# A change to a kernel

A Trainium2 kernel in raw Bass. Each change is traced through the code before it is run; then its result is given, and at the end why.

## The inputs

From the reference program:

~~~python
kernel_name = 'mk_seq_preln_d2_jaxref_r4_a28b4e'
~~~

The reference program's inputs, by name, type and shape:

~~~text
L0_attn_x: float32 [8, 512, 256]
L0_attn_Wqkv: float32 [768, 256]
L0_attn_bqkv: float32 [768]
L0_attn_Wproj: float32 [256, 256]
L0_attn_bproj: float32 [256]
L0_ffn_gate_w: float32 [256, 8]
L0_ffn_w1: float32 [8, 256, 1024]
L0_ffn_b1: float32 [8, 1024]
L0_ffn_w2: float32 [8, 1024, 256]
L0_ffn_b2: float32 [8, 256]
L1_attn_W_Q: float32 [16, 256, 1]
L1_attn_W_K: float32 [16, 256, 1]
L1_attn_W_V: float32 [16, 256, 64]
L1_attn_W_O: float32 [256, 64, 16]
L1_attn_ln1_w: float32 [256]
L1_attn_ln1_b: float32 [256]
L1_attn_ln2_w: float32 [256]
L1_attn_ln2_b: float32 [256]
L1_attn_W1: float32 [256, 1024]
L1_attn_b1: float32 [1024]
L1_attn_W2: float32 [1024, 256]
L1_attn_b2: float32 [256]
L1_ffn_router_w: float32 [256, 64]
L1_ffn_router_b: float32 [64]
L1_ffn_w1: float32 [64, 256, 64]
L1_ffn_b1: float32 [64, 64]
L1_ffn_w2: float32 [64, 64, 256]
L1_ffn_b2: float32 [64, 256]
L1_ffn_sw1: float32 [2, 256, 512]
L1_ffn_sb1: float32 [2, 512]
L1_ffn_sw2: float32 [2, 512, 256]
L1_ffn_sb2: float32 [2, 256]
~~~

## The kernel

This version passes the check below. Parts that the changes do not touch are left out, as marked.

~~~python
from contextlib import ExitStack
import numpy as np
import concourse.bass as bass
from concourse import mybir
F32 = mybir.dt.float32
F32R = mybir.dt.float32r
BF16 = mybir.dt.bfloat16
I32 = mybir.dt.int32
U32 = mybir.dt.uint32
ALU = mybir.AluOpType
ACT = mybir.ActivationFunctionType
AX = mybir.AxisListType
P = 128
B, S, D = 8, 512, 256
TOKENS = B * S
NT = TOKENS // P
TB = S // P
KC = D // P
# ... lines 19 to 25 left out
        self.sem = ctx.enter_context(nc.semaphore(name))
        self.name, self.per_turn, self.base, self.n = name, per_turn, base, 0
    def tick(self, amount=1):
        self.n += amount
        return amount
    def at(self, count, turn=None):
        return (0 if turn is None else turn * self.per_turn) + (self.base + count)
    def close(self):
        assert self.per_turn in (0, self.n), (self.name, self.n)
# ... lines 35 to 50 left out
def attention0_phase(nc, g, t):
    W3 = 3 * D
    with ExitStack() as ctx:
# ... lines 54 to 57 left out
        def sig(name, per_turn=0):
            return Signal(ctx, nc, "a0_" + name, per_turn)
# ... lines 60 to 65 left out
        HALF = P // 2
# ... lines 67 to 128 left out
        xT_done, xT_hi, xT_lo = sig("xT_done", KC), sig("xT_hi", KC), sig("xT_lo", KC)
# ... lines 130 to 177 left out
        def _(sp):
# ... lines 179 to 189 left out
            for j in range(2):
                rows = slice(j * HALF, (j + 1) * HALF)
                for u in range(2):
                    cut = slice(u * HALF, (u + 1) * HALF)
# ... lines 194 to 225 left out
        def _(dve):
# ... lines 227 to 265 left out
            def low_parts(s, k):
                for c in range(KC):
                    dve.wait_ge(xT_hi.sem, xT_hi.at(c + 1, s))
                    dve.tensor_tensor(xnT_lo[:, c, :], ring[k][:, c * S:(c + 1) * S], xnT_hi[:, c, :],
                                      ALU.subtract).then_inc(xT_lo.sem, xT_lo.tick())
            def biased(s, m, n, k):
                dve.wait_ge(qkv_done.sem, qkv_done.at(n + 1, s))
                dve.tensor_tensor(qk[:, n].rearrange("p q h d -> p (q h d)"), ring[k][:, 0:2 * D],
                                  bias_qkv[:, 0:2 * D],
                                  ALU.add).then_inc(qkv_taken.sem, qkv_taken.tick())
                dve.tensor_tensor(v_heads[m][:, n, :, 0:DH0], ring[k][:, 2 * D:W3].rearrange("p (h d) -> p h d", h=H0),
                                  bias_qkv[:, 2 * D:W3].rearrange("p (h d) -> p h d",
                                                                  h=H0), ALU.add).then_inc(qkv_taken.sem, qkv_taken.tick())
            def prepare():
# ... lines 280 to 283 left out
                free = att[:, :, :, :].rearrange("p (a q) h d -> p a q h d", a=2)
# ... lines 285 to 288 left out
            def low_att(s, k):
                for c in range(KC):
                    dve.wait_ge(attT_hi.sem, attT_hi.at(c + 1, s))
                    dve.tensor_tensor(xnT_lo[:, c, :], ring[k][:, c * S:(c + 1) * S], xnT_hi[:, c, :],
                                      ALU.subtract).then_inc(attT_lo.sem, attT_lo.tick())
            def add_proj(s, k):
                dve.wait_ge(bias_added.sem, bias_added.at(TB, s))
                for n in range(TB):
                    dve.wait_ge(proj_done.sem, proj_done.at(n // 2 * 2 + 2, s))
                    dve.tensor_tensor(g.x[:, s * TB + n, :], g.x[:, s * TB + n, :], tokens(k, n), ALU.add).then_inc(proj_added.sem,
                            proj_added.tick())
            def body(s, m, before, more):
                if more:
                    norm(s + 1)
                for what, r in ORDER:
# ... lines 304 to 318 left out
                    if what == "a2":
# ... lines 320 to 324 left out
                        dve.scalar_tensor_tensor(out=at[:, :, :, 1], in0=top[r % 2][:, :, :], scalar=-1.0,
                                                 in1=at[:, :, :,
                                                        0], op0=ALU.mult, op1=ALU.subtract).then_inc(max_ready.sem, max_ready.tick())
# ... lines 328 to 344 left out
        def _(act):
            def high_parts(s, k):
                for c in range(KC):
                    act.wait_ge(xT_done.sem, xT_done.at(c + 1, s))
                    act.activation(xnT_hi[:, c, :], ring[k][:, c * S:(c + 1) * S], ACT.Copy).then_inc(xT_hi.sem, xT_hi.tick())
# ... lines 350 to 380 left out
        def _(pe):
            def split_product(out, pairs):
                ops = [(l[a], r_[b]) for l, r_ in pairs for a, b in ((0, 0), (0, 1), (1, 0))]
# ... lines 384 to 393 left out
            def project(s, n, k):
                if n == 0:
                    pe.wait_ge(xT_lo.sem, xT_lo.at(KC, s))
# ... lines 397 to 414 left out
            def prepare():
                pe.wait_ge(w_split.sem, w_split.at(SPLITS))
                transpose_tokens(0, 0)
                for n in range(TB):
                    if n == 2:
                        pe.wait_ge(xT_lo.sem, xT_lo.at(KC, 0))
# ... lines 421 to 424 left out
            def wait_taken(what, r, s):
# ... lines 426 to 431 left out
                if what == "x":
                    pe.wait_ge(xT_lo.sem, xT_lo.at(KC, s + 1))
# ... lines 434 to 443 left out
            def body(s, m, before, more):
                pe.wait_ge(stacked.sem, stacked.at(2 * TB, s))
                absent = (() if before else ("t", "y")) + (() if more else ("x", "p"))
                for what, r in ORDER:
# ... lines 448 to 485 left out
                    elif what in ("a0", "a1", "a2"):
                        pe.wait_ge(evac.sem, evac.at(r + 1, s))
                        for tb, at in A_TILES[int(what[1])]:
                            diag = at + tb * P
                            for j in range(2):
                                rows = slice(j * HALF, (j + 1) * HALF)
                                pe.matmul(banks(k)[:, j, at:at + (tb + 1) * P], kq_T[rows, q_at(r), tb * P:(tb + 1) * P],
                                          kq_T[rows, k_at(r), 0:(tb + 1) * P], start=True, stop=False)
                            for u, cut in ((0, slice(0, P)), (1, slice(HALF, P))):
                                for j in range(2):
                                    rows = slice(j * HALF, (j + 1) * HALF)
                                    last = pe.matmul(banks(k)[:, j, diag + cut.start:diag + cut.stop], half_eye[rows, u, :],
                                                     mask_ts[rows, u, cut], start=False, stop=(u == 1))
                        last.then_inc(scores.sem, scores.tick())
                    elif what in ("b0", "b1", "b2"):
                        if what == "b0":
                            pe.wait_ge(max_evac.sem, max_evac.at(r + 1, s))
                        for sblk, at in B_TILES[int(what[1])]:
                            for j in range(2):
                                rows = slice(j * HALF, (j + 1) * HALF)
                                pe.matmul(banks(k)[:, j, at:at + S - sblk * P], kq_T[rows, k_at(r), sblk * P:(sblk + 1) * P],
                                          qT_max[r % 2][rows, sblk * P:S], start=True, stop=False)
                            for u, cut in ((0, slice(0, HALF)), (1, slice(0, P))):
                                for j in range(2):
                                    rows = slice(j * HALF, (j + 1) * HALF)
                                    last = pe.matmul(banks(k)[:, j, at + cut.start:at + cut.stop], half_eye[rows, u, :],
                                                     mask_st[rows, u, cut], start=False, stop=(u == 1))
                        last.then_inc(shifted.sem, shifted.tick())
                    elif what in ("v0", "v1", "v2", "v3"):
                        group, sblk = r // 2, int(what[1])
                        if sblk == 0:
# ... lines 517 to 519 left out
                            elif before:
# ... lines 521 to 525 left out
                                             probs[pair % 3][:, j, PROBS_AT[sblk]:PROBS_AT[sblk] + S - sblk * P],
                                             start=(sblk == 0), stop=(sblk == TB - 1))
                        if sblk == TB - 1:
                            last.then_inc(heads_done.sem, heads_done.tick())
                    elif what == "o":
                        pe.wait_ge(heads_out.sem, heads_out.at(r // 2 + 1, s))
                        for n in range(TB):
                            last = pe.transpose(pT[:, n * P:(n + 1) * P], heads_T[:, n * P:(n + 1) * P], g.ident[:, :])
                        last.then_inc(heads_turned.sem, heads_turned.tick())
            def finish():
                pe.wait_ge(probs_ready.sem, probs_ready.at(3 * PAIRS, B - 1))
                transpose_att(B - 1, 0)
                project_att(B - 1, 1)
            turns(pe, prepare, body, finish)
E0, F0 = 8, 1024
# ... lines 541 to 547 stand in the diff
    with ExitStack() as ctx:
        def sb(name, shape, dt=F32):
            return ctx.enter_context(nc.sbuf_tensor("r0_" + name, shape, dt))
        def sig(name, per_turn=0, base=0):
            return Signal(ctx, nc, "r0_" + name, per_turn, base)
        gate_raw = sb("gate_raw", [P, KC, E0])
        gate_hi, gate_lo = sb("gate_hi", [P, KC, E0], F32R), sb("gate_lo", [P, KC, E0], F32R)
        tri_raw, tri, ones = sb("tri_raw", [P, P]), sb("tri", [P, P], BF16), sb("ones", [P, P], BF16)
        expert_ids, slot_ids = sb("expert_ids", [P, NT, E0]), sb("slot_ids", [1, MAPPED, E0])
        stats, mv = sb("stats", [P, NT, 6]), sb("mv", [P, NT, 2])
        var, rstd, newton, half, three_halves = (sb(n_, [P, NT]) for n_ in ("var", "rstd", "newton", "half", "three_halves"))
        yT_hi, yT_lo = ([sb(f"yT_{part}{q}", [P, KC, S], F32R) for q in range(2)] for part in ("hi", "lo"))
        y_now = [sb(f"y_now{q}", [P, TB, D]) for q in range(2)]
        masked = sb("masked", [P, NT, E0])
        y_kept = sig("y_kept", 2, 2)
        logits = sb("logits", [P, NT, E0])
        A, C = sb("A", [P, NT, E0]), sb("C", [P, NT, E0])
        pick = [sb(f"pick{k}", [P, NT, E0]) for k in range(2)]
        best = [sb(f"best{k}", [P, NT]) for k in range(2)]
        first = sb("first", [P, NT])
        both = [sb(f"both{k}", [P, NT, E0], BF16) for k in range(3)]
        rank = sb("rank", [P, NT, E0])
        count, slots, slots_i = sb("count", [P, E0]), sb("slots", [P, E0]), sb("slots_i", [P, E0], I32)
        upto, base, one8 = sb("upto", [P, E0]), sb("base", [P, E0]), sb("one8", [P, E0])
# ... lines 572 to 578 left out
        y_ready, transposed, hi_ready, lo_ready = sig("y_ready", 2 * TB), sig("transposed", 2 * KC), sig("hi_ready",
# ... lines 580 to 615 left out
        def _(dve):
# ... lines 617 to 626 left out
            dve.tensor_scalar(var[:, :], mv[:, :, 1], EPS, None, ALU.add).then_inc(stat_step.sem, stat_step.tick())
# ... lines 628 to 636 left out
            dve.tensor_tensor(gate_lo[:, :, :], gate_raw[:, :, :], gate_hi[:, :, :], ALU.subtract).then_inc(split.sem,
# ... lines 638 to 640 left out
            with dve.Fori(0, B // 2) as i:
                for q in range(2):
                    dve.wait_ge(y_kept.sem, y_kept.at(q - 1, i))
                    for n in range(TB):
                        at = (i * 2 + q) * TB + n
                        dve.tensor_scalar(y_now[q][:, n, :], g.x[:, at, :], mv[:, bass.ds(at, 1), 0], rstd[:, bass.ds(at, 1)],
                                          ALU.subtract, ALU.mult).then_inc(y_ready.sem, y_ready.tick())
                for q in range(2):
                    for c in range(KC):
                        dve.wait_ge(hi_ready.sem, hi_ready.at(q * KC + c + 1, i))
                        dve.tensor_tensor(yT_lo[q][:, c, :], yT_ps[q][:, c * S:(c + 1) * S], yT_hi[q][:, c, :],
                                          ALU.subtract).then_inc(lo_ready.sem, lo_ready.tick())
# ... lines 653 to 660 left out
            for k in range(2):
# ... lines 662 to 666 left out
                dve.scalar_tensor_tensor(out=C[:, :, :], in0=expert_ids[:, :, :], scalar=float(-E0), in1=A[:, :, :],
                                         op0=ALU.add, op1=ALU.mult).then_inc(route_step.sem, route_step.tick())
# ... lines 669 to 671 left out
                dve.tensor_scalar(first[:, :], first[:, :], float(E0), None, ALU.add).then_inc(route_step.sem,
# ... lines 673 to 677 left out
                if k == 0:
                    dve.tensor_scalar(A[:, :, :], pick[0][:, :, :], -2.0 * HUGE, HUGE, ALU.mult,
                                      ALU.add).then_inc(route_step.sem, route_step.tick())
# ... lines 681 to 685 left out
            dve.tensor_tensor(first[:, :], best[1][:, :], best[0][:, :], ALU.subtract).then_inc(exp_step.sem, exp_step.tick())
            dve.wait_ge(exp_step.sem, exp_step.at(exp_step.n))
            dve.tensor_tensor(both[0][:, :, :], pick[0][:, :, :], pick[1][:, :, :], ALU.add).then_inc(route_step.sem,
# ... lines 689 to 691 left out
            while hop < NT:
                dst = both[1 + k % 2]
                dve.tensor_copy(dst[:, 0:hop, :], src[:, 0:hop, :]).then_inc(route_step.sem, route_step.tick())
                dve.tensor_tensor(dst[:, hop:NT, :], src[:, hop:NT, :], src[:, 0:NT - hop, :],
                                  ALU.add).then_inc(route_step.sem, route_step.tick())
# ... lines 697 to 705 left out
            dve.tensor_copy(count[:, :], count_ps[:, 0:E0]).then_inc(route_step.sem, route_step.tick())
            dve.wait_ge(route_step.sem, route_step.at(route_step.n))
            dve.tensor_scalar(slots_i[:, :], count[:, :], float(SLOT_TOKENS - 1), None, ALU.add).then_inc(route_step.sem,
# ... lines 709 to 715 left out
            dve.tensor_tensor_scan(upto[:, :], one8[:, :], slots[:, :], 0.0, ALU.mult, ALU.add).then_inc(route_step.sem,
                    route_step.tick())
            dve.wait_ge(route_step.sem, route_step.at(route_step.n))
            dve.tensor_tensor(base[:, :], upto[:, :], slots[:, :], ALU.subtract).then_inc(route_step.sem, route_step.tick())
            dve.wait_ge(route_step.sem, route_step.at(route_step.n))
            dve.tensor_scalar(base[:, :], base[:, :], float(SLOT_TOKENS), None, ALU.mult).then_inc(route_step.sem,
                    route_step.tick())
            dve.wait_ge(route_step.sem, route_step.at(route_step.n))
            dve.tensor_tensor(rank[:, :, :], rank[:, :, :], base[:, :].unsqueeze(1).broadcast_to([P, NT, E0]),
                              ALU.add).then_inc(route_step.sem, route_step.tick())
            dve.wait_ge(route_step.sem, route_step.at(route_step.n))
            for k in range(2):
# ... lines 728 to 730 left out
                dve.tensor_reduce(row_f[:, :], A[:, :, :], AX.X, ALU.add).then_inc(route_step.sem, route_step.tick())
# ... lines 732 to 738 left out
            dve.tensor_reduce(over[:, :], o[:, :, :], AX.X, ALU.add).then_inc(route_step.sem, route_step.tick())
            dve.wait_ge(route_step.sem, route_step.at(route_step.n))
            dve.tensor_scalar(over[:, :], over[:, :], float(E0 - 1), None, ALU.min).then_inc(route_step.sem, route_step.tick())
# ... lines 742 to 745 left out
            dve.tensor_scalar(first[:, :], g.share[1][:, :], 1.0, None, ALU.add).then_inc(route_step.sem, route_step.tick())
# ... lines 747 to 753 left out
        def _(act):
            with act.Fori(0, B // 2) as i:
# ... lines 756 to 760 left out
                for q in range(2):
                    act.wait_ge(y_ready.sem, y_ready.at((q + 1) * TB, i))
                    act.activation(g.y[:, bass.ds((i * 2 + q) * TB, TB), :], y_now[q][:, :, :],
# ... lines 764 to 767 left out
        def _(pe):
            pe.wait_ge(split.sem, split.at(5))
            with pe.Fori(0, B // 2) as i:
                for q in range(2):
                    pe.wait_ge(y_ready.sem, y_ready.at((q + 1) * TB, i))
# ... lines 773 to 777 left out
                for q in range(2):
                    pe.wait_ge(lo_ready.sem, lo_ready.at((q + 1) * KC, i))
                    for n in range(TB):
                        cols = slice(n * P, (n + 1) * P)
                        ops = [(a[:, c, cols], b_[:, c, :]) for c in range(KC)
                               for a, b_ in ((yT_hi[q], gate_hi), (yT_hi[q], gate_lo), (yT_lo[q], gate_hi))]
                        for m, (l, r_) in enumerate(ops):
                            last = pe.matmul(lg_ps[q][:, n * E0:(n + 1) * E0], l, r_, start=(m == 0), stop=(m == len(ops) - 1))
                    last.then_inc(logits_done.sem, logits_done.tick())
            pe.wait_ge(picked.sem, picked.at(1))
            pe.matmul(rank_ps[:, 0:NT * E0], tri[:, :], both[0][:, :, :].rearrange("p n e -> p (n e)"), start=True, stop=False)
            total = g.total
            pe.matmul(rank_ps[:, E0:NT * E0], ones[:, :], total[:, 0:NT - 1, :].rearrange("p n e -> p (n e)"), start=False,
                      stop=True)
            pe.matmul(count_ps[:, 0:E0], ones[:, :], total[:, NT - 1, :], start=True, stop=True).then_inc(ranked.sem,
                    ranked.tick())
def experts0_phase(nc, g, t):
    with ExitStack() as ctx:
        def sb(name, shape, dt=F32):
            return ctx.enter_context(nc.sbuf_tensor("e0_" + name, shape, dt))
        def sig(name, per_turn=0, base=0):
            return Signal(ctx, nc, "e0_" + name, per_turn, base)
        w1, w2 = sb("w1", [P, KC, F0]), sb("w2", [P, FC0, D])
        w1_parts = [[sb(f"w1_{part}{k}", [P, KC, F0], F32R) for part in ("hi", "lo")] for k in range(2)]
        w2_parts = [[sb(f"w2_{part}{k}", [P, FC0, D], F32R) for part in ("hi", "lo")] for k in range(2)]
        b1, b2 = [sb(f"b1_{k}", [P, FC0]) for k in range(2)], [sb(f"b2_{k}", [P, D]) for k in range(2)]
        xs = [sb(f"xs{k}", [P, ST, D]) for k in range(2)]
        xT_hi, xT_lo = (sb(f"xT_{part}", [P, KC, SLOT_TOKENS], F32R) for part in ("hi", "lo"))
        h = sb("h", [P, FC0, SLOT_TOKENS])
        h_parts = [sb(f"h_{part}", [P, FC0, SLOT_TOKENS], F32R) for part in ("hi", "lo")]
        ys = [sb(f"ys{k}", [P, ST, D]) for k in range(2)]
        x_ps = ctx.enter_context(nc.psum_tensor("e0_x_ps", [P, KC * SLOT_TOKENS], F32))
# ... lines 810 to 820 stand in the diff
        h_hi, h_lo = sig("h_hi", 2 * BANKS, BANKS), sig("h_lo", 2 * BANKS, BANKS)
        y_done, y_ready = sig("y_done", 2, 1), sig("y_ready", 2 * ST, ST)
        stored = [sig(f"stored{k}", 16, 16) for k in range(2)]
        block = ctx.enter_context(nc.Block())
        rows_in = t["sorted_x"].rearrange("(s n p) d -> s p n d", p=P, n=ST)
# ... lines 826 to 837 stand in the diff
            sp.dma_start(w2[:, :, :], t["w2_0"][bass.ds(e, 1)].rearrange("o (c p) d -> p (o c) d",
                                                                         p=P)).then_inc(w2_loaded.sem, 16)
        def transpose_x(pe, kn):
            for c in range(KC):
                for n in range(ST):
                    at = c * SLOT_TOKENS + n * P
                    last = pe.transpose(x_ps[:, at:at + P], xs[kn][:, n, c * P:(c + 1) * P], g.ident[:, :])
            last.then_inc(x_transposed.sem, 1)
        flat = lambda ap: ap.rearrange("p c t -> p (c t)")
        @block.sync
        def _(sp):
            load(sp, 0, 0, lambda what: None)
# ... lines 850 to 862 stand in the diff
        def _(pool):
            for k in range(2):
                pool.dma_start(t["sorted_y"][SLOTS * SLOT_TOKENS + k * P:SLOTS * SLOT_TOKENS + (k + 1) * P, :],
                               g.x[:, 0, :]).then_inc(stored[k].sem, stored[k].base)
# ... lines 867 to 884 stand in the diff
                dve.memset(g.scratch[:, k:k + 1], 0.0).then_inc(sem.sem, sem.base)
            dve.memset(g.scratch[:, 8:9], 0.0).then_inc(x_transposed.sem, 1)
# ... lines 887 to 987 stand in the diff
F1 = 1024
FC1 = F1 // P
COS_EPS = 1e-6
def attention1_phase(nc, g, t):
    with ExitStack() as ctx:
        def sb(name, shape, dt=F32):
            return ctx.enter_context(nc.sbuf_tensor("a1_" + name, shape, dt))
        def ps(name):
            return ctx.enter_context(nc.psum_tensor("a1_" + name, [P, S], F32))
        def sig(name, per_turn=0, base=0):
            return Signal(ctx, nc, "a1_" + name, per_turn, base)
        QUAD = 32
        ROWS = QUAD + H1
        parts = lambda name, shape: [sb(f"{name}_{part}", shape, F32R) for part in ("hi", "lo")]
        wqk, wv, wo = parts("wqk", [P, KC, 2, ROWS]), parts("wv", [P, KC, HD1]), parts("wo", [P, HC, D])
        w1, w2 = parts("w1", [P, KC, F1]), parts("w2", [P, FC1, D])
        scale1, shift1, scale2, shift2 = (sb(n_, [P, KC]) for n_ in ("scale1", "shift1", "scale2", "shift2"))
        b1 = sb("b1", [P, FC1])
# ... lines 1006 to 1029 left out
        hidden = [running_hidden[:, 2 + m, :] for m in range(2)]
# ... lines 1031 to 1033 left out
        v_ps, run_ps, h_ps = [ps("v0_ps"), ps("v1_ps")], ps("run_ps"), ps("h_ps")
# ... lines 1035 to 1113 left out
        def _(pool):
# ... lines 1115 to 1128 left out
            def residual(s):
                for n in range(TB):
                    pool.wait_ge(mixed_ready.sem, mixed_ready.at(n + 1, s))
                    pool.tensor_tensor(g.x[:, s * TB + n, :], g.x[:, s * TB + n, :], mixed[:, n, :],
                                       ALU.add).then_inc(x_plus.sem, x_plus.tick())
            for n in range(STAGES):
                s, c, done, u = n // HC, n % HC, n - 1, n - BACK
                if 0 <= u < CHUNKS:
                    pool.wait_ge(hid_hi.sem, hid_hi.at(u + 1))
                    pool.tensor_tensor(hidden_parts[:, u % 2, 1, :], hidden[u % 2][:, :], hidden_parts[:, u % 2, 0, :],
                                       ALU.subtract).then_inc(hid_lo.sem, hid_lo.tick())
                if c == 2 and live(s - 1):
                    residual(s - 1)
                if 0 <= done < CHUNKS:
# ... lines 1143 to 1145 left out
                    pool.tensor_tensor(heads[done % 2][:, :], weighted[:, done % 2, 0, :], weighted[:, done % 2, 1, :],
                                       ALU.add).then_inc(heads_ready.sem, heads_ready.tick())
                    pool.wait_ge(heads_hi.sem, heads_hi.at(done + 1))
                    pool.tensor_tensor(head_parts[:, done % 2, 1, :], heads[done % 2][:, :], head_parts[:, done % 2, 0, :],
                                       ALU.subtract).then_inc(heads_lo.sem, heads_lo.tick())
# ... lines 1151 to 1153 left out
        def _(dve):
# ... lines 1155 to 1165 left out
            def low_weights(pieces):
                for m in pieces:
                    _, _, c, n = BIG[m]
                    dve.wait_ge(piece_hi.sem, piece_hi.at(m + 1))
                    dve.tensor_tensor(part_of(m, 1), raw(m, c, n), part_of(m, 0), ALU.subtract).then_inc(split.sem, split.tick())
            PIECES_AT = {8: (0, 1), 14: (2,), 20: (3,), 26: (4,)}
            for n in range(NT):
                dve.wait_ge(gathered[n % RING].sem, gathered[n % RING].at(32 * (n // RING + 1)))
                for k in range(2):
                    dve.scalar_tensor_tensor(out=g.x[:, n, :], in0=got(n, k), scalar=g.share[k][:, n:n + 1],
                                             in1=g.x[:, n, :], op0=ALU.mult, op1=ALU.add).then_inc(combined.sem, combined.tick())
# ... lines 1177 to 1184 left out
            dve.tensor_scalar(var[:, 0, :], mv[:, :, 1], EPS, None, ALU.add).then_inc(stat_step.sem, stat_step.tick())
            dve.tensor_scalar(var[:, 1, :], mv[:, :, 1], 1.0 + EPS, EPS * EPS, ALU.mult, ALU.add).then_inc(stat_step.sem, stat_step.tick())
# ... lines 1187 to 1193 left out
            for k in range(2):
                dve.tensor_tensor(b2_rows[QUAD:QUAD + 1, k, :], b2_raw[:, :], b2_rows[0:1, 0, :],
                                  ALU.subtract).then_inc(stat_step.sem, stat_step.tick())
# ... lines 1197 to 1203 left out
            def front(s, m, at):
                if at == "norm":
                    for n in range(TB):
                        dve.tensor_scalar(zf[:, n, :], g.x[:, s * TB + n, :], mv[:, bass.ds(s * TB + n, 1), 0],
                                          token(twice, s, n),
                                          ALU.subtract, ALU.mult).then_inc(znF.sem, znF.tick())
                if at in ("low0", "low1"):
                    c = int(at[3])
                    dve.wait_ge(yF_hi.sem, yF_hi.at(c + 1, s))
                    dve.tensor_tensor(front_T[m][1][:, c, :], yT[:, c, :], front_T[m][0][:, c, :],
                                      ALU.subtract).then_inc(yF_lo.sem, yF_lo.tick())
                if at == "keys":
                    dve.wait_ge(trig_ready.sem, trig_ready.at(1, s))
                    dve.tensor_tensor_scan(run[0:ROWS, :], ones[0:ROWS, :].broadcast_to([ROWS, S]), trig[:, 1, :], 0.0,
                                           ALU.mult, ALU.add).then_inc(front_step.sem, front_step.tick())
# ... lines 1219 to 1226 left out
            def back(s, at):
                if at == "mix":
                    back_step.n = seeded2.n = 0
                    dve.wait_ge(wo_done.sem, wo_done.at(HC, s))
                    for n in range(TB):
                        dve.scalar_tensor_tensor(out=mixed[:, n, :], in0=g.x[:, s * TB + n, :], scalar=token(rstd, s, n),
                                                 in1=tile_of(wo_ps, n),
                                                 op0=ALU.mult, op1=ALU.add).then_inc(mixed_ready.sem, mixed_ready.tick())
# ... lines 1235 to 1242 left out
                    dve.tensor_scalar(var2[:, :], mv2[:, :, 1], EPS, None, ALU.add).then_inc(back_step.sem, back_step.tick())
# ... lines 1244 to 1251 left out
                if at == "low":
                    for c in range(KC):
                        dve.wait_ge(yB_hi.sem, yB_hi.at(c + 1, s))
                        dve.tensor_tensor(back_T[1][:, c, :], yT[:, c, :], back_T[0][:, c, :],
                                          ALU.subtract).then_inc(yB_lo.sem, yB_lo.tick())
# ... lines 1257 to 1318 left out
        def _(act):
# ... lines 1320 to 1329 left out
            def front(s, m, at):
                if at in ("turn0", "turn1"):
                    channels(s, int(at[4]), h_ps, trF, yF_full, yF_hi, front_T[m], scale1, shift1)
                if at == "angles":
# ... lines 1334 to 1337 left out
                    act.activation(trig[:, :, :], trig[:, :, :], ACT.Sin, scale=float(np.pi / 4),
                                   bias=phase[0:ROWS, :]).then_inc(trig_ready.sem, trig_ready.tick())
# ... lines 1340 to 1345 left out
            def hidden_chunk(u):
# ... lines 1347 to 1349 left out
                act.activation(hidden[u % 2][:, :], h_ps[:, :], ACT.Gelu_apprx_tanh,
                               bias=b1[:, u % FC1:u % FC1 + 1]).then_inc(hid_ready.sem, hid_ready.tick())
# ... lines 1352 to 1374 left out
        def _(pe):
            pe.wait_ge(split.sem, split.at(len(BIG)))
            TERMS = ((0, 0), (0, 1), (1, 0))
            def product(out, pairs):
                ops = [(l[a], r[b]) for l, r in pairs for a, b in TERMS]
# ... lines 1380 to 1490 left out
CH = ROUTED + SHARED
FAR = -3.0e38
def experts1_phase(nc, g, t, out):
    with ExitStack() as ctx:
# ... lines 1495 to 1498 left out
        def sig(name, per_turn=0, base=0):
            return Signal(ctx, nc, "e1_" + name, per_turn, base)
        parts = lambda name, shape: [sb(f"{name}_{part}", shape, F32R) for part in ("hi", "lo")]
        w1, w2 = parts("w1", [P, KC, CH * P]), parts("w2", [P, CH, D])
        BIASES = E1 + 2
        b2 = sb("b2", [P, D])
        b1 = sb("b1", [P, CH])
# ... lines 1506 to 1524 left out
        h_parts = [parts(f"h{k}", [P, S]) for k in range(2)]
        h_ps = [ps("h0_ps"), ps("h1_ps")]
        pro_ps = ps("pro_ps")
        y_ps = [ps(f"y{n}_ps") for n in range(TB)]
        small, staged, w_hi, w_ready = sig("small"), [sig(f"staged{k}") for k in range(2)], sig("w_hi"), sig("w_ready")
        x_loaded = sig("x_loaded", 16)
# ... lines 1531 to 1539 left out
        up_done, h_ready = sig("up_done", CH), sig("h_ready", CH)
        scaled = sig("scaled", ROUTED)
        h_hi, h_lo, down_done = sig("h_hi", CH), sig("h_lo", CH), sig("down_done", CH - 1)
        y_done, added = sig("y_done", TB), sig("added", TB, 1)
        res_loaded, stored = sig("res_loaded", 16), sig("stored", 16, 16)
# ... lines 1545 to 1780 left out
        def _(pe):
            pe.wait_ge(w_ready.sem, w_ready.at(AHEAD))
            TERMS = ((0, 0), (0, 1), (1, 0))
# ... lines 1784 to 1808 left out
            def body(i, more, first):
                pe.wait_ge(y_lo.sem, y_lo.at(KC, i))
                def up(c):
# ... lines 1812 to 1815 left out
                    ops = [(w1[a][:, k, c * P:(c + 1) * P], yT[b][:, k, :]) for k in range(KC) for a, b in TERMS]
# ... lines 1817 to 1847 left out
def build(nc, t, out):
    with ExitStack() as ctx:
# ... lines 1850 to 1854 left out
        t["sorted_x"] = nc.dram_tensor("sorted_x", [MAPPED * SLOT_TOKENS, D], F32, kind="Internal").ap()
# ... lines 1856 to 1933 left out
~~~

## The check

Each version is built for the chip and then run in the instruction-level simulator with its race detector on. The run must end, and the outputs must be finite and agree with the reference within bounds. A version can fail by a data race, a semaphore race, a deadlock, NaN or inf, wrong values, a read of memory that it has not written, or a refusal by the build. The simulator fills memory that was never written with NaN and refuses most reads of bytes that still belong to an earlier tile.

## Change 1, to the kernel above

~~~diff
--- before.py
+++ after.py
@@ -541,7 +541,7 @@
 FC0 = F0 // P
 SLOT_TOKENS = 256
 ST = SLOT_TOKENS // P
-SLOTS = TOKENS * 2 // SLOT_TOKENS + E0
+SLOTS = (TOKENS * 2 + E0 * (SLOT_TOKENS - 1)) // SLOT_TOKENS
 MAPPED = SLOTS + 1
 HUGE = 1.0e38
 def route0_phase(nc, g, t):
@@ -810,11 +810,13 @@
         h_ps = ctx.enter_context(nc.psum_tensor("e0_h_ps", [P, FC0 * SLOT_TOKENS], F32))
         y_ps = [ctx.enter_context(nc.psum_tensor(f"e0_y_ps{n}", [P, 512], F32)) for n in range(ST)]
         TURNS = SLOTS // 2
+        assert SLOTS == 2 * TURNS + 1
         PER_BANK = 512 // SLOT_TOKENS
         BANKS = FC0 // PER_BANK
         w1_loaded, w2_loaded = sig("w1_loaded", 32, 16), sig("w2_loaded", 32, 16)
-        rest_loaded = [sig("rest_loaded0", 48, 48), sig("rest_loaded1", 48, 0)]
-        w1_split, w2_hi, w2_lo = sig("w1_split", 4, 2), sig("w2_hi", 2, 1), sig("w2_lo", 2, 1)
+        x_loaded = sig("x_loaded", 32, 16)
+        rest_loaded = [sig("rest_loaded0", 32, 32), sig("rest_loaded1", 32, 0)]
+        w1_split, w2_hi, w2_lo = sig("w1_split", 6, 3), sig("w2_hi", 2, 1), sig("w2_lo", 2, 1)
         x_hi, x_lo = sig("x_hi", 2, 1), sig("x_lo", 2, 1)
         x_transposed = sig("x_transposed", 2, 2)
         h_done, h_ready = sig("h_done", 2 * BANKS, BANKS), sig("h_ready", 2 * FC0, FC0)
@@ -826,12 +828,13 @@
         rows_out = t["sorted_y"].rearrange("(s n p) d -> s p n d", p=P, n=ST)
         def load(sp, slot, kn, free):
             e = sp.value_load(g.slot_expert[0:1, bass.ds(slot, 1)], min_val=0, max_val=E0 - 1)
+            free("x")
+            sp.dma_start(xs[kn][:, :, :], rows_in[bass.ds(slot,
+                                                          1)].rearrange("o p n d -> p (o n) d")).then_inc(x_loaded.sem, 16)
             free("w1")
             sp.dma_start(w1[:, :, :], t["w1_0"][bass.ds(e, 1)].rearrange("o (c p) f -> p (o c) f",
                                                                          p=P)).then_inc(w1_loaded.sem, 16)
             free("rest")
-            sp.dma_start(xs[kn][:, :, :], rows_in[bass.ds(slot,
-                                                          1)].rearrange("o p n d -> p (o n) d")).then_inc(rest_loaded[kn].sem, 16)
             sp.dma_start(b1[kn][:, :], t["b1_0"][bass.ds(e, 1)].rearrange("o p c -> p (o c)")).then_inc(rest_loaded[kn].sem, 16)
             sp.dma_start(b2[kn][:, :], t["b2_0"][bass.ds(e, 1)].rearrange("o d -> (o d)").partition_broadcast(P)).then_inc(rest_loaded[kn].sem, 16)
             free("w2")
@@ -850,13 +853,14 @@
             with sp.Fori(0, TURNS) as i:
                 for k in range(2):
                     def free(what):
-                        if what == "w1":
-                            sp.wait_ge(w1_split.sem, w1_split.at(2 * k, i))
+                        if what == "x":
+                            sp.wait_ge(x_transposed.sem, x_transposed.at(k - 1, i))
+                        elif what == "w1":
+                            sp.wait_ge(w1_split.sem, w1_split.at(3 * k, i))
                         elif what == "w2":
                             sp.wait_ge(w2_hi.sem, w2_hi.at(k, i))
                             sp.wait_ge(w2_lo.sem, w2_lo.at(k, i))
                         else:
-                            sp.wait_ge(x_transposed.sem, x_transposed.at(k - 1, i))
                             sp.wait_ge(y_ready.sem, y_ready.at(k * ST, i))
                     load(sp, i * 2 + (k + 1), 1 - k, free)
         @block.gpsimd
@@ -867,18 +871,22 @@
             pool.wait_ge(w2_hi.sem, w2_hi.at(0))
             pool.tensor_tensor(w2_parts[0][1][:, :, :], w2[:, :, :], w2_parts[0][0][:, :, :],
                                ALU.subtract).then_inc(w2_lo.sem, 1)
-            with pool.Fori(0, TURNS) as i:
-                for k in range(2):
+            def store_slot(k, i, slot, more):
+                if more:
                     pool.wait_ge(w2_hi.sem, w2_hi.at(k + 1, i))
                     pool.wait_ge(y_done.sem, y_done.at(k, i))
                     hi, lo = w2_parts[1 - k]
                     pool.tensor_tensor(lo[:, :, :], w2[:, :, :], hi[:, :, :], ALU.subtract).then_inc(w2_lo.sem, w2_lo.tick())
-                    pool.wait_ge(y_ready.sem, y_ready.at((k + 1) * ST, i))
-                    pool.dma_start(rows_out[bass.ds(i * 2 + k, 1)].rearrange("o p n d -> p (o n) d"),
-                                   ys[k][:, :, :]).then_inc(stored[k].sem, stored[k].tick(16))
+                pool.wait_ge(y_ready.sem, y_ready.at((k + 1) * ST, i))
+                pool.dma_start(rows_out[bass.ds(slot, 1)].rearrange("o p n d -> p (o n) d"),
+                               ys[k][:, :, :]).then_inc(stored[k].sem, stored[k].tick(16))
+            with pool.Fori(0, TURNS) as i:
+                for k in range(2):
+                    store_slot(k, i, i * 2 + k, True)
                 w2_lo.close()
+            store_slot(0, TURNS, SLOTS - 1, False)
             for k in range(2):
-                pool.wait_ge(stored[k].sem, 16 + 16 * TURNS)
+                pool.wait_ge(stored[k].sem, 16 + 16 * (TURNS + 1 - k))
         @block.vector
         def _(dve):
             for k, sem in enumerate((h_hi, h_lo, y_ready, h_ready, h_done, y_done)):
@@ -887,101 +895,120 @@
             dve.wait_ge(w1_loaded.sem, w1_loaded.at(0))
             dve.tensor_copy(w1_parts[0][0][:, :, :], w1[:, :, :]).then_inc(w1_split.sem, 1)
             dve.wait_ge(w1_split.sem, 1)
-            dve.tensor_tensor(w1_parts[0][1][:, :, :], w1[:, :, :], w1_parts[0][0][:, :, :],
-                              ALU.subtract).then_inc(w1_split.sem, 1)
+            halves = [slice(m * F0 // 2, (m + 1) * F0 // 2) for m in range(2)]
+            for f in halves:
+                dve.tensor_tensor(w1_parts[0][1][:, :, f], w1[:, :, f], w1_parts[0][0][:, :, f],
+                                  ALU.subtract).then_inc(w1_split.sem, 1)
             dve.wait_ge(x_hi.sem, x_hi.at(0))
             dve.tensor_tensor(flat(xT_lo[:, :, :]), x_ps[:, :], flat(xT_hi[:, :, :]), ALU.subtract).then_inc(x_lo.sem, 1)
-            with dve.Fori(0, TURNS) as i:
-                for k in range(2):
-                    hi, lo = w1_parts[1 - k]
-                    def hidden(b):
-                        cut = slice(PER_BANK * b, PER_BANK * (b + 1))
-                        dve.wait_ge(h_ready.sem, h_ready.at(k * FC0 + PER_BANK * (b + 1), i))
-                        dve.tensor_copy(h_parts[0][:, cut, :], h[:, cut, :]).then_inc(h_hi.sem, h_hi.tick())
-                        dve.wait_ge(h_hi.sem, h_hi.at(h_hi.n, i))
-                        dve.tensor_tensor(h_parts[1][:, cut, :], h[:, cut, :], h_parts[0][:, cut, :],
-                                          ALU.subtract).then_inc(h_lo.sem, h_lo.tick())
-                    dve.wait_ge(y_done.sem, y_done.at(k, i))
-                    hidden(0)
-                    hidden(1)
+            def slot(k, i, more):
+                hi, lo = w1_parts[1 - k]
+                def hidden(b):
+                    cut = slice(PER_BANK * b, PER_BANK * (b + 1))
+                    dve.wait_ge(h_ready.sem, h_ready.at(k * FC0 + PER_BANK * (b + 1), i))
+                    dve.tensor_copy(h_parts[0][:, cut, :], h[:, cut, :]).then_inc(h_hi.sem, h_hi.tick())
+                    dve.wait_ge(h_hi.sem, h_hi.at(h_hi.n, i))
+                    dve.tensor_tensor(h_parts[1][:, cut, :], h[:, cut, :], h_parts[0][:, cut, :],
+                                      ALU.subtract).then_inc(h_lo.sem, h_lo.tick())
+                def low_half(f):
+                    dve.tensor_tensor(lo[:, :, f], w1[:, :, f], hi[:, :, f], ALU.subtract).then_inc(w1_split.sem, w1_split.tick())
+                dve.wait_ge(y_done.sem, y_done.at(k, i))
+                hidden(0)
+                hidden(1)
+                if more:
                     dve.wait_ge(w1_loaded.sem, w1_loaded.at(16 * (k + 1), i))
                     dve.wait_ge(h_done.sem, h_done.at(k * BANKS, i))
                     dve.tensor_copy(hi[:, :, :], w1[:, :, :]).then_inc(w1_split.sem, w1_split.tick())
                     dve.wait_ge(w1_split.sem, w1_split.at(w1_split.n, i))
-                    hidden(2)
-                    hidden(3)
+                hidden(2)
+                hidden(3)
+                if more:
                     dve.wait_ge(x_hi.sem, x_hi.at(k + 1, i))
                     dve.tensor_tensor(flat(xT_lo[:, :, :]), x_ps[:, :], flat(xT_hi[:, :, :]),
                                       ALU.subtract).then_inc(x_lo.sem, x_lo.tick())
-                    dve.tensor_tensor(lo[:, :, :], w1[:, :, :], hi[:, :, :], ALU.subtract).then_inc(w1_split.sem,
-                            w1_split.tick())
-                    dve.wait_ge(y_done.sem, y_done.at(k + 1, i))
-                    dve.wait_ge(stored[k].sem, stored[k].at(0, i))
-                    dve.wait_ge(rest_loaded[k].sem, rest_loaded[k].at(48 * k, i))
-                    for n in range(ST):
-                        dve.tensor_tensor(ys[k][:, n, :], y_ps[n][:, 0:D], b2[k][:, :], ALU.add).then_inc(y_ready.sem,
-                                y_ready.tick())
+                    for f in halves:
+                        low_half(f)
+                dve.wait_ge(y_done.sem, y_done.at(k + 1, i))
+                dve.wait_ge(stored[k].sem, stored[k].at(0, i))
+                dve.wait_ge(rest_loaded[k].sem, rest_loaded[k].at(32 * k, i))
+                for n in range(ST):
+                    dve.tensor_tensor(ys[k][:, n, :], y_ps[n][:, 0:D], b2[k][:, :], ALU.add).then_inc(y_ready.sem,
+                            y_ready.tick())
+            with dve.Fori(0, TURNS) as i:
+                for k in range(2):
+                    slot(k, i, True)
                 for sem in (h_hi, h_lo, w1_split, x_lo, y_ready):
                     sem.close()
+            for sem in (h_hi, h_lo, y_ready):
+                sem.n = 0
+            slot(0, TURNS, False)
         @block.scalar
         def _(act):
             act.wait_ge(w2_loaded.sem, w2_loaded.at(0))
             act.activation(w2_parts[0][0][:, :, :], w2[:, :, :], ACT.Copy).then_inc(w2_hi.sem, 1)
             act.wait_ge(x_transposed.sem, x_transposed.at(0))
             act.activation(flat(xT_hi[:, :, :]), x_ps[:, :], ACT.Copy).then_inc(x_hi.sem, 1)
-            with act.Fori(0, TURNS) as i:
-                for k in range(2):
-                    act.wait_ge(rest_loaded[k].sem, rest_loaded[k].at(48 * k, i))
-                    for b in range(BANKS):
-                        act.wait_ge(h_done.sem, h_done.at(k * BANKS + b + 1, i))
-                        act.wait_ge(h_lo.sem, h_lo.at((k - 1) * BANKS + b + 1, i))
-                        for f in range(PER_BANK * b, PER_BANK * (b + 1)):
-                            at = f * SLOT_TOKENS
-                            act.activation(h[:, f, :], h_ps[:, at:at + SLOT_TOKENS], ACT.Gelu,
-                                           bias=b1[k][:, f:f + 1]).then_inc(h_ready.sem, h_ready.tick())
+            def slot(k, i, more):
+                act.wait_ge(rest_loaded[k].sem, rest_loaded[k].at(32 * k, i))
+                for b in range(BANKS):
+                    act.wait_ge(h_done.sem, h_done.at(k * BANKS + b + 1, i))
+                    act.wait_ge(h_lo.sem, h_lo.at((k - 1) * BANKS + b + 1, i))
+                    for f in range(PER_BANK * b, PER_BANK * (b + 1)):
+                        at = f * SLOT_TOKENS
+                        act.activation(h[:, f, :], h_ps[:, at:at + SLOT_TOKENS], ACT.Gelu,
+                                       bias=b1[k][:, f:f + 1]).then_inc(h_ready.sem, h_ready.tick())
+                if more:
                     act.wait_ge(x_transposed.sem, x_transposed.at(k + 1, i))
-                    act.wait_ge(h_done.sem, h_done.at((k + 1) * BANKS,
-                                                      i))
+                    act.wait_ge(h_done.sem, h_done.at((k + 1) * BANKS, i))
                     act.activation(flat(xT_hi[:, :, :]), x_ps[:, :], ACT.Copy).then_inc(x_hi.sem, x_hi.tick())
                     act.wait_ge(w2_loaded.sem, w2_loaded.at(16 * (k + 1), i))
                     act.wait_ge(y_done.sem, y_done.at(k, i))
                     act.activation(w2_parts[1 - k][0][:, :, :], w2[:, :, :], ACT.Copy).then_inc(w2_hi.sem, w2_hi.tick())
+            with act.Fori(0, TURNS) as i:
+                for k in range(2):
+                    slot(k, i, True)
                 for sem in (h_ready, w2_hi, x_hi):
                     sem.close()
+            slot(0, TURNS, False)
         @block.tensor
         def _(pe):
-            pe.wait_ge(rest_loaded[0].sem, rest_loaded[0].at(0))
+            pe.wait_ge(x_loaded.sem, x_loaded.at(0))
             transpose_x(pe, 0)
+            def slot(k, i, more):
+                pe.wait_ge(x_lo.sem, x_lo.at(k, i))
+                for b in range(BANKS):
+                    if b in (0, BANKS // 2):
+                        pe.wait_ge(w1_split.sem, w1_split.at(3 * k - (b == 0), i))
+                    pe.wait_ge(h_ready.sem, h_ready.at((k - 1) * FC0 + PER_BANK * (b + 1),
+                                                       i))
+                    for f in range(PER_BANK * b, PER_BANK * (b + 1)):
+                        ops = [(w1_parts[k][a][:, c, f * P:(f + 1) * P], (xT_hi, xT_lo)[m][:, c, :])
+                               for c in range(KC) for a, m in ((0, 0), (0, 1), (1, 0))]
+                        at = f * SLOT_TOKENS
+                        for m, (l, r) in enumerate(ops):
+                            last = pe.matmul(h_ps[:, at:at + SLOT_TOKENS], l, r, start=(m == 0), stop=(m == len(ops) - 1))
+                    last.then_inc(h_done.sem, h_done.tick())
+                if more:
+                    pe.wait_ge(x_loaded.sem, x_loaded.at(16 * (k + 1), i))
+                    transpose_x(pe, 1 - k)
+                pe.wait_ge(w2_hi.sem, w2_hi.at(k, i))
+                pe.wait_ge(w2_lo.sem, w2_lo.at(k, i))
+                pe.wait_ge(y_ready.sem, y_ready.at(k * ST, i))
+                for b in range(BANKS):
+                    pe.wait_ge(h_lo.sem, h_lo.at(k * BANKS + b + 1, i))
+                    for f in range(PER_BANK * b, PER_BANK * (b + 1)):
+                        for n in range(ST):
+                            for m, (a, w) in enumerate(((0, 0), (0, 1), (1, 0))):
+                                last = pe.matmul(y_ps[n][:, 0:D], h_parts[a][:, f, n * P:(n + 1) * P],
+                                                 w2_parts[k][w][:, f, :],
+                                                 start=(f == 0 and m == 0), stop=(f == FC0 - 1 and m == 2))
+                last.then_inc(y_done.sem, y_done.tick())
             with pe.Fori(0, TURNS) as i:
                 for k in range(2):
-                    pe.wait_ge(w1_split.sem, w1_split.at(2 * k, i))
-                    pe.wait_ge(x_lo.sem, x_lo.at(k, i))
-                    for b in range(BANKS):
-                        pe.wait_ge(h_ready.sem, h_ready.at((k - 1) * FC0 + PER_BANK * (b + 1),
-                                                           i))
-                        for f in range(PER_BANK * b, PER_BANK * (b + 1)):
-                            ops = [(w1_parts[k][a][:, c, f * P:(f + 1) * P], (xT_hi, xT_lo)[m][:, c, :])
-                                   for c in range(KC) for a, m in ((0, 0), (0, 1), (1, 0))]
-                            at = f * SLOT_TOKENS
-                            for m, (l, r) in enumerate(ops):
-                                last = pe.matmul(h_ps[:, at:at + SLOT_TOKENS], l, r, start=(m == 0), stop=(m == len(ops) - 1))
-                        last.then_inc(h_done.sem, h_done.tick())
-                    pe.wait_ge(rest_loaded[1 - k].sem, rest_loaded[1 - k].at(48, i))
-                    transpose_x(pe, 1 - k)
-                    pe.wait_ge(w2_hi.sem, w2_hi.at(k, i))
-                    pe.wait_ge(w2_lo.sem, w2_lo.at(k, i))
-                    pe.wait_ge(y_ready.sem, y_ready.at(k * ST, i))
-                    for b in range(BANKS):
-                        pe.wait_ge(h_lo.sem, h_lo.at(k * BANKS + b + 1, i))
-                        for f in range(PER_BANK * b, PER_BANK * (b + 1)):
-                            for n in range(ST):
-                                for m, (a, w) in enumerate(((0, 0), (0, 1), (1, 0))):
-                                    last = pe.matmul(y_ps[n][:, 0:D], h_parts[a][:, f, n * P:(n + 1) * P],
-                                                     w2_parts[k][w][:, f, :],
-                                                     start=(f == 0 and m == 0), stop=(f == FC0 - 1 and m == 2))
-                    last.then_inc(y_done.sem, y_done.tick())
+                    slot(k, i, True)
                 for sem in (h_done, y_done):
                     sem.close()
+            slot(0, TURNS, False)
 H1, DH1 = 16, 64
 HD1 = H1 * DH1
 HC = HD1 // P
~~~

### Trace

1. Hunks in order.
- `SLOTS` formula: sizes of `sorted_x`, `slot_ids`, the spare rows of `sorted_y`, and `TURNS`.
- Signals: new `x_loaded` (32 per turn, base 16), `rest_loaded` 48 to 32, `w1_split` 4 to 6 with base 3, and a new assert.
- `load`: the `xs` DMA comes first, behind `free("x")`, and counts on `x_loaded`.
- `free`: the `x_transposed` wait moves from the rest branch to the "x" branch; the w1 count becomes `3 * k`.
- Pool: body moved into `store_slot`, one extra slot after the loop, new final counts.
- DVE: w1 low part in halves, `slot` function, epilogue, `n` resets.
- ACT: `slot` function and epilogue.
- PE: prologue waits on `x_loaded`, split w1 waits, epilogue.

2. Slot count. TOKENS = 4096, so (8192 + 8*255)//256 = 10232//256 = 39. Can the experts need more? The sum of ceil(c/256) over 8 experts is at most floor((8192 + 2040)/256) = 39, so no. TURNS = 19 and 39 = 2*19 + 1, so the assert holds. MAPPED = 40. The loop loads slot `i * 2 + (k + 1)`: first 1, last 36 + 2 = 38, which is SLOTS-1 and in range. Spare rows of `sorted_y` run from 39*256 to 40*256; its declaration is left out.

3. `w1_split` counts. The prologue adds 1 (hi) + 1 + 1 (halves) = 3 = base. SP at i=0: k=0 waits 3, k=1 waits 6, so `w1` is overwritten only after both halves of the previous slot. PE at k=0, b=0 waits 3-1 = 2: hi and the first half, columns 0..511, which are f = 0..3, i.e. banks 0 and 1. At b=2 it waits 3, which covers columns 512..1023. DVE `at(w1_split.n, i)` is 4 at k=0 and 7 at k=1, each the hi copy just issued. The overwritten `w1_parts[1 - k]` is protected by `h_done.at(k * BANKS, i)`: 4 at k=0, meaning the previous odd slot's matmuls are done. Middle trip i=9, k=0: PE waits 56 then 57; completed before it are 3 + 54 = 57. Consistent.

4. `rest_loaded`. Index 0: 32 in the prologue and 32 per turn at k=1; readers wait 32i+32. Index 1: 32 per turn at k=0; readers wait `at(32, i)` = 32i+32. The two DMAs of one group are always awaited at their total. The next group on that semaphore is held by `y_ready.at(k * ST, i)`, after b1 and b2 have been consumed. Closed by that wait.

5. Epilogue, turn 19. PE: `x_lo.at(0,19)` = 39, made by 1 + 38. `w2_hi.at(0,19)` = 39 likewise. DVE: `stored[0].at(0,19)` = 320 = 16 + 19*16; `rest_loaded[0].at(0,19)` = 640 = 32 + 19*32. `h_hi.n` is reset to 0, so `at(h_hi.n, i)` runs base+1 to base+4 over turn 19; without the reset it would be one turn too high. Pool final: index 0 expects 16+320, issued 16+20*16; index 1 expects 16+304, issued 16+19*16. No count is short, and no hang shows here. The closes stay inside the loops, before epilogue ticks.

6. PSUM reuse. PE's `transpose_x(pe, 1 - k)` overwrites `x_ps` after `x_lo.at(k, i)`, which follows both readers. ACT rewrites `xT_hi` after `h_done.at((k + 1) * BANKS, i)`, and DVE rewrites `xT_lo` after the ACT copy. `h_ps` banks are guarded by `h_ready.at((k - 1) * FC0 + PER_BANK * (b + 1), i)`. No disorder.

7. The moved wait on `x_transposed` (base 2, 2 per turn). Its first two increments are DVE's `dve.memset(g.scratch[:, 8:9], 0.0).then_inc(x_transposed.sem, 1)` and PE's prologue `transpose_x(pe, 0)`. SP at i=0, k=0 waits `at(-1, 0)` = 1. Which increment meets it? Before the change SP first waited `w1_split` ≥ 2, made by DVE after its memset, so the 1 was already there. Now that wait comes later, and SP reaches the threshold with nothing ordering it against either increment. The memset or the transpose can be first.

8. Does that let two x DMAs share a count? SP's prologue `load(sp, 0, 0, lambda what: None)` issues xs[0] on `x_loaded` and three more groups, without a wait. Then at i=0, k=0 it waits only `x_transposed` ≥ 1, which the memset alone gives, and issues slot 1 into xs[1], again on `x_loaded` +16. PE meanwhile sits at `pe.wait_ge(x_loaded.sem, x_loaded.at(0))` = 16. Nothing in SP's path shows xs[0] landed. The Trainium skill's DMA page says completion is not FIFO per issuing engine, that up to 16 engines each post part of the count, and that two DMAs in flight on one semaphore can satisfy the earlier threshold before the earlier transfer has fully landed. So 16 can be made from slot 1's increments, and PE transposes an xs[0] that is not complete.

9. Is this only a start-up case? At trip i, k=0 SP waits 2i+1: the memset plus 2i transposes, i.e. slots 0..2i-1. It then issues slot 2i+1 while slot 2i's x load, issued one load earlier, need not have landed. Middle trip i=9: 19 is met by slots 0..17, slot 18's x can be in flight, slot 19's is issued. At k=1, 2i+2 covers slots 0..2i, while slot 2i+1 can be in flight. The waits between (w1_split, y_ready, w2_hi, w2_lo) concern slot s-1 weights and slot s-2 outputs, none the x load of slot s. The former `rest_loaded[kn]` pair kept the parities apart; the single `x_loaded` does not.

10. Does the buffer itself get overwritten too soon? xs[0] is reloaded at k=1, i=0 behind 2, the memset plus transpose 0, so both increments are required. That overwrite is ordered; the fault lies in the arrival count.

11. Weighing: slot arithmetic, w1 halves and epilogue counts agree. The fault is a wait at 16 on `x_loaded` that either of two unordered DMA increments can meet, met at the very start and repeated each slot, accompanied by the SP wait at 1 that DVE or PE can meet. In a simulation where DMAs happen to land in order the values would stay right, so the likely report is a semaphore race. A data race on xs[0] is the same fault seen from the memory side and ranks second. A checker that treats one queue as ordered could let it through.

Verdict before the run: it fails with a semaphore race (chance of passing: 13 in 100).

### Result

The version failed with a semaphore race.

~~~text
SemaphoreRace: PE (I-6935) increments semaphore 162:e0_x_transposed from 1 to 2 and is not ordered after SP (I-19368)'s wait for it >= 1, which can be met by DVE (I-6656) (incremented it to 1) and also by this update: on hardware the wait may pass after either.
~~~

## Trying a fix

Step 7 found this fault: semaphore 162 is `x_transposed`, SP's I-19368 is the wait for 1, DVE's I-6656 the memset and PE's I-6935 the prologue transpose. The repair tried here is to require both, and also to land each x load before the next, which cures steps 8 and 9.

~~~diff
--- before.py
+++ after.py
@@ -855,5 +855,5 @@
                     def free(what):
                         if what == "x":
-                            sp.wait_ge(x_transposed.sem, x_transposed.at(k - 1, i))
+                            sp.wait_ge(x_transposed.sem, x_transposed.at(k, i))
                         elif what == "w1":
                             sp.wait_ge(w1_split.sem, w1_split.at(3 * k, i))
~~~

The first wait becomes 2, which needs the memset and transpose 0. Each later one needs slot s transposed before slot s+1 is loaded, so PE has passed its `x_loaded` wait first, and transpose s+1 follows SP's wait. Transpose s precedes the `w1_split` count that SP awaits next, so no cycle of waits arises. The x load stays ahead of the w1 load. The remaining risk is a hidden fault in the epilogue or in left-out users of `SLOTS`. Chance of passing: 88 in 100.

The patched version passed the check.

The run confirms that the patched wait removes the race and that no second fault shows in the check; the patched version was not run on a chip. One sentence of the try is too wide: transpose s precedes the `w1_split` count that SP awaits next only from slot 1 on. At the start DVE makes all 3 of those increments before its `x_hi` wait; there is still no cycle, because transpose 0 needs only the x load that the prologue issued without a wait. The patch cures the fault at the one line that set it off. It gives up one overlap: slot s+1's x load can no longer be issued while slot s's load or transpose is pending. The x load still comes ahead of the w1 load, as the change wanted.

## Why change 1 failed

An increment that a wait for at least a count did not count is safe when it is ordered after the wait, or after the increments that the wait counted. Here PE's prologue transpose is ordered neither after SP's wait for 1 nor after DVE's memset, so either increment can meet the wait, as the message reports. Before the change the same wait followed `w1_split.at(2 * k, i)`, which asks for 2 at the start. DVE makes those increments after its memset, so the lower threshold was already met in a fixed order.

A chip could be harmed, though not through the reported pair alone, since xs[1] is unused at that point. The weak wait lets two x DMAs be in flight on `x_loaded`. The Trainium skill's DMA page says such increments can fill the earlier threshold before the earlier data has landed, so PE could transpose an incomplete xs[0]. Not run.

The trace in hindsight. Step 7 decided it: it computed the threshold and named both increments. Steps 8 and 9 added the consequence on `x_loaded`, which step 11 ranked as the main fault, while the message reports the `x_transposed` wait. Whether the checker would also flag `x_loaded` was not run. The patched version does not have that second fault, because its wait of 2i+2+k requires the transpose of slot 2i+k before slot 2i+k+1 is loaded.

Step 2 left the declaration of `sorted_y` open as left out; the patched version passed with the same slot counts, which settles that for the check.

To carry over. When a semaphore wait is moved ahead of other waits, recount which increments can meet its first threshold, seed increments included, and which earlier wait had fixed their order. When DMAs for alternating buffers are put on one semaphore and a reader waits for one of them alone, check that the issuer waits for proof that the previous one landed, or give each buffer its own semaphore.
